# FFN hidden-layer matmuls moved from fp32 to a three-term fp16 high/low split, with on-chip per-row power-of-two scaling and transposition of W1

A Trainium2 kernel in raw Bass, reviewed for correctness before it was run.

## The reference

~~~python
import numpy as np
import jax
import jax.numpy as jnp
def _softmax(x, axis=-1):
    return jax.nn.softmax(x, axis=axis)
def _gelu(x):
    return jax.nn.gelu(x, approximate=True)
def _silu(x):
    return jax.nn.silu(x)
def _sigmoid(x):
    return jax.nn.sigmoid(x)
def _layernorm(x, axis=-1, eps=1e-05):
    m = jnp.mean(x, axis=axis, keepdims=True)
    v = jnp.var(x, axis=axis, keepdims=True)
    return (x - m) / jnp.sqrt(v + eps)
def _scatter_add(tgt, idx, src, axis=0):
    return tgt.at[idx].add(src)
def _segment_sum(src, seg, n):
    return jax.ops.segment_sum(src, seg, n)
kernel_name = 'mk_macaron_d1_jaxref_r8_658e68'
def setup_inputs(seed: int=0):
    np.random.seed(seed)
    _w = jnp.asarray
    def _L0_attn_setup():
        import jax, jax.numpy as jnp
        import numpy as np
        D_MODEL = 128
        N_HEADS = 16
        HEAD_DIM = D_MODEL // N_HEADS
        SCALE = HEAD_DIM ** (-0.5)
        def apply_rotary(x):
            seq_len = x.shape[-2]
            freqs = 10000.0 ** (jnp.arange(0, HEAD_DIM, 2.0, dtype=jnp.float32) / HEAD_DIM)
            t = jnp.arange(seq_len, dtype=jnp.float32)
            angles = t[:, None] * freqs[None, :]
            sin = jnp.sin(angles)[None, None]
            cos = jnp.cos(angles)[None, None]
            x1, x2 = (x[..., ::2], x[..., 1::2])
            return jnp.concatenate([x1 * cos - x2 * sin, x2 * cos + x1 * sin], axis=-1)
        key = jax.random.key(seed)
        ks = jax.random.split(key, 5)
        B, T = (2, 256)
        std = D_MODEL ** (-0.5)
        return {'x': jax.random.normal(ks[0], (B, T, D_MODEL), dtype=jnp.float32), 'qkv_w': jax.random.normal(ks[1], (D_MODEL, 3 * D_MODEL), dtype=jnp.float32) * std, 'qkv_b': jnp.zeros((3 * D_MODEL,), dtype=jnp.float32), 'out_w': jax.random.normal(ks[2], (D_MODEL, D_MODEL), dtype=jnp.float32) * std, 'out_b': jnp.zeros((D_MODEL,), dtype=jnp.float32)}
    _L0_attn_in = _L0_attn_setup()
    def _L0_ffn_setup():
        import jax, jax.numpy as jnp
        import numpy as np
        B, T, C = (4, 256, 128)
        E, F, K = (8, 256, 2)
        key = jax.random.key(seed)
        k0, k1, k2, k3 = jax.random.split(key, 4)
        s = lambda d: 1.0 / np.sqrt(d)
        x = jax.random.normal(k0, (B, T, C), dtype=jnp.float32)
        Wr = jax.random.normal(k1, (E, C), dtype=jnp.float32) * s(C)
        W1 = jax.random.normal(k2, (E, 2 * F, C), dtype=jnp.float32) * s(C)
        W2 = jax.random.normal(k3, (E, C, F), dtype=jnp.float32) * s(F)
        return {'x': x, 'Wr': Wr, 'W1': W1, 'W2': W2}
    _L0_ffn_in = _L0_ffn_setup()
    _d = {'L0_attn_x': _L0_attn_in['x'], 'L0_attn_qkv_w': _L0_attn_in['qkv_w'], 'L0_attn_qkv_b': _L0_attn_in['qkv_b'], 'L0_attn_out_w': _L0_attn_in['out_w'], 'L0_attn_out_b': _L0_attn_in['out_b'], 'L0_ffn_Wr': _L0_ffn_in['Wr'], 'L0_ffn_W1': _L0_ffn_in['W1'], 'L0_ffn_W2': _L0_ffn_in['W2']}
    _x0 = _d['L0_attn_x']
    _d['L0_attn_x'] = jax.random.normal(jax.random.fold_in(jax.random.key(seed), 1), (4, 1024, 128), dtype=_x0.dtype)
    del _x0
    return _d
def reference(L0_attn_x, L0_attn_qkv_w, L0_attn_qkv_b, L0_attn_out_w, L0_attn_out_b, L0_ffn_Wr, L0_ffn_W1, L0_ffn_W2):
    def _L0_attn_ref(x, qkv_w, qkv_b, out_w, out_b):
        import jax, jax.numpy as jnp
        import numpy as np
        D_MODEL = 128
        N_HEADS = 16
        HEAD_DIM = D_MODEL // N_HEADS
        SCALE = HEAD_DIM ** (-0.5)
        def apply_rotary(x):
            seq_len = x.shape[-2]
            freqs = 10000.0 ** (jnp.arange(0, HEAD_DIM, 2.0, dtype=jnp.float32) / HEAD_DIM)
            t = jnp.arange(seq_len, dtype=jnp.float32)
            angles = t[:, None] * freqs[None, :]
            sin = jnp.sin(angles)[None, None]
            cos = jnp.cos(angles)[None, None]
            x1, x2 = (x[..., ::2], x[..., 1::2])
            return jnp.concatenate([x1 * cos - x2 * sin, x2 * cos + x1 * sin], axis=-1)
        B, T, D = x.shape
        qkv = x @ qkv_w + qkv_b
        q, k, v = jnp.split(qkv, 3, axis=-1)
        def to_heads(a):
            return a.reshape(B, T, N_HEADS, HEAD_DIM).transpose(0, 2, 1, 3)
        q, k, v = (to_heads(q), to_heads(k), to_heads(v))
        q = apply_rotary(q)
        k = apply_rotary(k)
        scores = jnp.einsum('bhqd,bhkd->bhqk', q, k) * SCALE
        weights = jax.nn.softmax(scores, axis=-1)
        attn = jnp.einsum('bhqk,bhkd->bhqd', weights, v)
        attn = attn.transpose(0, 2, 1, 3).reshape(B, T, D)
        return attn @ out_w + out_b
    def _L0_ffn_ref(x, Wr, W1, W2):
        import jax, jax.numpy as jnp
        import numpy as np
        B, T, C = (4, 256, 128)
        E, F, K = (8, 256, 2)
        Bb, Tt, Cc = x.shape
        flat = x.reshape(-1, Cc)
        N = flat.shape[0]
        logits = flat @ Wr.T
        weights, ids = jax.lax.top_k(logits, K)
        weights = jax.nn.softmax(weights, axis=-1)
        rows = jnp.arange(N)[:, None]
        router_weights = jnp.zeros((N, E), dtype=flat.dtype).at[rows, ids].add(weights)
        h = jnp.einsum('nc,efc->nef', flat, W1)
        val, gate = (h[..., :F], h[..., F:])
        act = val * jax.nn.silu(gate)
        expert_outputs = jnp.einsum('nef,ecf->nec', act, W2)
        out = jnp.einsum('nec,ne->nc', expert_outputs, router_weights)
        return out.reshape(Bb, Tt, Cc)
    x = L0_attn_x
    x = x + 0.5 * _L0_ffn_ref(_layernorm(x, axis=-1), L0_ffn_Wr, L0_ffn_W1, L0_ffn_W2)
    x = x + _L0_attn_ref(_layernorm(x, axis=-1), L0_attn_qkv_w, L0_attn_qkv_b, L0_attn_out_w, L0_attn_out_b)
    x = x + 0.5 * _L0_ffn_ref(_layernorm(x, axis=-1), L0_ffn_Wr, L0_ffn_W1, L0_ffn_W2)
    return x
_drawn_inputs = setup_inputs
def setup_inputs(seed=0):
    import zlib
    import numpy as np
    out = dict(_drawn_inputs(seed))
    spreads = {'L0_attn_qkv_b': (0.0, 0.1), 'L0_attn_out_b': (0.0, 0.1)}
    factors = {}
    for name, (base, spread) in spreads.items():
        noise = np.random.default_rng([zlib.crc32(name.encode()), seed]).standard_normal(out[name].shape)
        drawn = base * np.exp(spread * noise) if base else spread * noise
        out[name] = jnp.asarray(drawn.astype(out[name].dtype))
    for name, factor in factors.items():
        out[name] = (out[name] * factor).astype(out[name].dtype)
    return out
~~~

## The kernel before

This version passed the check below.

Parts that the change does not touch are left out, as marked.

~~~python
from contextlib import ExitStack
import numpy as np
import concourse.bass as bass
from concourse import mybir
F32 = mybir.dt.float32
BF16 = mybir.dt.bfloat16
U32 = mybir.dt.uint32
I32 = mybir.dt.int32
ALU = mybir.AluOpType
ACT = mybir.ActivationFunctionType
AX_X = mybir.AxisListType.X
P = 128
B, T, D = 4, 1024, 128
H, HD = 16, 8
E, F = 8, 256
N = B * T
EPS = 1e-5
SCALE = float(HD) ** -0.5
CH = 512
TPC = CH // P
NCH = N // CH
CPB = T // CH
NH = B * H
KB = T // P
PARTS = 3
STACK = PARTS * PARTS * HD
FILLED = 96
ROWS = FILLED + PARTS
QG = T // 4
VW = 32
QSLOTS = 4
PSLOTS = 4
HALVES = 2 * KB
NEWTON = 3
def at_least(eng, sem, count):
    if isinstance(count, int) and count <= 0:
        return
    eng.wait_ge(sem, count)
class Order:
    def __init__(self, eng, sem):
        self.eng, self.sem, self.base, self.k = eng, sem, 0, 0
    def start(self, base):
        self.base, self.k = base, 0
# ... lines 44 to 46 left out
    def wait(self):
        self.eng.wait_ge(self.sem, self.base + self.k)
    def then(self, ins):
        self.mark(ins)
        self.wait()
def steps(eng, count, per, body):
    rounds = count // per
    for u in range(per):
        body(0, u)
    with eng.Fori(1, rounds - 1) as r:
        for u in range(per):
            body(r, u)
    for u in range(per):
        body(rounds - 1, u)
def build(nc, x_in, qkv_w, qkv_b, v_b, out_w, out_b, wr_t, w1_t, w2_t, cos_t, sin_t, out):
    q_stack = nc.dram_tensor("q_stack", (NH, PARTS, HD, T), BF16).ap()
    k_stack = nc.dram_tensor("k_stack", (NH, PARTS, HD, T), BF16).ap()
    o_parts = nc.dram_tensor("o_parts", (NH, P, QG), F32).ap()
    with ExitStack() as ctx:
        def sb(name, shape, dt=F32):
            return ctx.enter_context(nc.sbuf_tensor(name, shape, dt))
        def sem(name):
            return ctx.enter_context(nc.semaphore(name))
        w1 = sb("w1", [P, E, 2 * F])
        w2 = sb("w2", [P, E, F // P, D])
        wr = sb("wr", [P, E])
        wqkv = sb("wqkv", [P, 5, D])
        bqk = sb("bqk", [P, 4])
        bv = sb("bv", [P, D])
        wo = sb("wo", [P, D])
        bo = sb("bo", [P, D])
        cos = sb("cos", [P, T])
        sin = sb("sin", [P, T])
# ... lines 80 to 82 left out
        X = sb("X", [P, N // P, D])
        V = sb("V", [P, B, H, KB, HD])
        stats = sb("stats", [P, TPC, 6])
        mv = sb("mv", [P, TPC, 2])
        var = sb("var", [P, TPC])
        half_var = sb("half_var", [P, TPC])
        rstd = sb("rstd", [P, TPC])
        tmp = sb("tmp", [P, TPC])
        xn = sb("xn", [P, 2, TPC, D])
        xnT = sb("xnT", [P, 2, CH])
        x2n = sb("x2n", [P, TPC, D])
        x2T = sb("x2T", [P, CH])
        logits = sb("logits", [P, TPC, E])
        top = sb("top", [P, TPC, 8])
        top_id = sb("top_id", [P, TPC, 8], U32)
        top_idf = sb("top_idf", [P, TPC, 2])
        gap = sb("gap", [P, TPC])
        tanh_gap = sb("tanh_gap", [P, TPC])
        wt = sb("wt", [P, 2, TPC])
        pick = sb("pick", [P, 2, TPC, E])
# ... lines 103 to 109 left out
        Q = sb("Q", [P, QSLOTS, T], BF16)
        K = sb("K", [P, QSLOTS, T], BF16)
# ... lines 112 to 122 left out
        ps = ctx.enter_context(nc.psum_tensor("ps", [P, 8, 512], F32))
# ... lines 124 to 138 left out
        x_loaded = [sem("x_loaded0"), sem("x_loaded_rest")]
        consts_ready = sem("consts_ready")
        stacks_ready = sem("stacks_ready")
        pool_order = sem("pool_order")
        norm_order = sem("norm_order")
        route_order = sem("route_order")
        xn_ready = sem("xn_ready")
        xT_in_psum = sem("xT_in_psum")
        xnT_ready = sem("xnT_ready")
        logits_in_psum = sem("logits_in_psum")
        gap_ready = sem("gap_ready")
        tanh_ready = sem("tanh_ready")
        route_ready = sem("route_ready")
        gate_in_psum = sem("gate_in_psum")
        value_in_psum = sem("value_in_psum")
        silu_done = sem("silu_done")
        act_ready = sem("act_ready")
        y_in_psum = sem("y_in_psum")
        acc_done = sem("acc_done")
# ... lines 158 to 193 left out
        block = ctx.enter_context(nc.Block())
        @block.sync
        def _(sp):
            def load_x(c0, c1, done):
                sp.dma_start(X[:, TPC * c0:TPC * c1, :],
                             x_in[CH * c0:CH * c1, :].rearrange("(t p) d -> p t d", p=P)).then_inc(done, 16)
            load_x(0, 1, x_loaded[0])
            sp.dma_start(wr[:], wr_t).then_inc(router_loaded, 16)
            for e in range(E):
                sp.dma_start(w1[:, e, :], w1_t[:, e, :]).then_inc(expert_loaded[e], 16)
                sp.dma_start(w2[:, e, :, :], w2_t[:, e, :, :]).then_inc(expert_loaded[e], 16)
                if e == 0:
                    load_x(1, NCH, x_loaded[1])
            for where, weight in ((wqkv[:], qkv_w), (bqk[:], qkv_b), (bv[:], v_b.to_broadcast((P, D))), (wo[:], out_w),
                                  (bo[:], out_b.to_broadcast((P, D))), (cos[:], cos_t), (sin[:], sin_t)):
                sp.dma_start(where, weight).then_inc(w_loaded, 16)
            def store_parts(r, u):
                for w, stack in ((0, q_stack), (1, k_stack)):
                    sp.wait_ge(lo_ready, 4 * r + 2 * u + w + 1)
                    for i in range(PARTS):
                        dst = stack[bass.ds(r * H, H), i, :, u * CH:(u + 1) * CH]
                        sp.dma_start(dst, parts[:, w, i, :]).then_inc(stored[w], 16)
            for u in range(CPB):
                store_parts(0, u)
# ... lines 218 to 221 left out
            for w in range(2):
                sp.wait_ge(stored[w], 16 * PARTS * (NCH - 1))
            def load_head(r, u):
                n = QSLOTS * r + u
                at_least(sp, probs_used, KB * (n - QSLOTS + 1))
                q_part = q_stack[bass.ds(n, 1)].rearrange("n i d t -> n (i d) t").to_broadcast((PARTS, PARTS * HD, T))
                sp.dma_start(Q[0:STACK, u, :], q_part).then_inc(head_loaded[u], 16)
                for j in range(PARTS):
                    at = j * PARTS * HD
                    sp.dma_start(K[at:at + PARTS * HD, u, :],
                                 k_stack[bass.ds(n, 1), j, :, :].to_broadcast((PARTS, HD, T))).then_inc(head_loaded[u], 16)
            def load_mrow(r, u):
                n = QSLOTS * r + u
                sp.wait_ge(mrow_ready, n + 1)
                sp.dma_start(Q[FILLED:ROWS, u, :].rearrange("p (t c) -> p t c", t=KB),
                             mrow[:, u % 2, :]).then_inc(mrow_loaded[u], 16)
            def store_o(r, u):
                n = QSLOTS * r + u
                sp.wait_ge(ot_ready, n + 1)
                sp.dma_start(o_parts[bass.ds(n, 1)].rearrange("n p q -> (n p) q"), ot[:, u % 2, :]).then_inc(ot_stored[u % 2], 16)
            def later(r, u, by):
                return r + (u + by) // QSLOTS, (u + by) % QSLOTS
            sp.wait_ge(stacks_ready, 1)
            load_head(0, 0)
            load_head(0, 1)
# ... lines 247 to 249 left out
            for w in range(2):
                sp.wait_ge(stored[w], 16 * PARTS * NCH)
            def head(r, u, load=True, rows=True):
                if load:
                    load_head(*later(r, u, 3))
# ... lines 255 to 258 left out
            def load_att(r, u):
                c = CPB * r + u
                at_least(sp, proj_in_psum, c)
                for g in range(2):
                    src = o_parts[bass.ds(r * H, H)]
                    at = 32 * (2 * u + g)
                    sp.dma_start(att[:, g * QG:(g + 1) * QG], src[:, at:at + HD, :]).then_inc(att_loaded, 16)
                    sp.dma_start(den[:, g * QG:(g + 1) * QG], src[:, at + HD:at + 2 * HD, :]).then_inc(att_loaded, 16)
            for u in range(QSLOTS):
                head(0, u)
# ... lines 269 to 272 left out
            for u in range(QSLOTS):
                head(last, u, load=u < 1, rows=u < 3)
                if u == 2:
                    for s in range(2):
                        sp.wait_ge(ot_stored[s], 16 * (NH // 2 - 1))
                    load_att(0, 0)
            store_o(last, QSLOTS - 1)
            for s in range(2):
                sp.wait_ge(ot_stored[s], 16 * NH // 2)
            def store_out(c):
                sp.wait_ge(acc_done, E * (NCH + c + 1))
                row = c * CH
                sp.dma_start(out[bass.ds(row, CH), :].rearrange("(t p) d -> p t d", p=P),
# ... lines 286 to 293 left out
            for u in range(CPB):
                store_out(NCH - CPB + u)
            sp.wait_ge(out_stored, 16 * NCH)
        @block.gpsimd
        def _(pool):
# ... lines 299 to 302 left out
            for e in range(E):
                seq.then(nc.gpsimd.memset(expert_id[:, e:e + 1], float(e)))
            nc.gpsimd.tensor_copy(identb[:], ident[:]).then_inc(consts_ready, 1)
            seq.then(nc.gpsimd.memset(vh[:], 1.0))
            seq.then(nc.gpsimd.memset(Q[64:96, :, :], 0.0))
# ... lines 308 to 310 left out
            def split(r, u):
                for w in range(2):
                    z = 4 * r + 2 * u + w
                    pool.wait_ge(rot_ready, z + 1)
                    at_least(pool, mid_ready, z - 1)
                    nc.gpsimd.tensor_tensor(qf[:, w, :], rot[:, w, 0, :], rot[:, w, 1, :], ALU.add).then_inc(rot_sum, 1)
                    pool.wait_ge(rot_sum, z + 1)
                    pool.wait_ge(hi_ready, z + 1)
                    nc.gpsimd.tensor_tensor(rest[:, w, :], qf[:, w, :], parts[:, w, 0, :], ALU.subtract).then_inc(rest_ready, 1)
                    pool.wait_ge(rest_ready, z + 1)
                    pool.wait_ge(mid_ready, z + 1)
                    nc.gpsimd.tensor_tensor(parts[:, w, 2, :], rest[:, w, :], parts[:, w, 1, :], ALU.subtract).then_inc(lo_ready, 1)
            steps(pool, NCH, CPB, split)
            PER = 4
            order0 = seq.base + seq.k
            def max_parts(r, u):
# ... lines 327 to 337 left out
                seq.then(nc.gpsimd.tensor_copy(mparts[:, s, 1, :], negm[:, 1, :]))
                nc.gpsimd.tensor_tensor(mparts[:, s, 2, :], negm[:, 1, :], mparts[:, s, 1, :], ALU.subtract).then_inc(mparts_ready, 1)
            def v_head(r, u):
                n = QSLOTS * r + u
# ... lines 342 to 347 left out
            pool.wait_ge(stacks_ready, 1)
            def head(r, u):
                v_head(r, u)
                max_parts(r, u)
            steps(pool, NH, QSLOTS, head)
        @block.scalar
        def _(sc):
            def xT_copy(p, k, bank=tpsum):
                sc.wait_ge(xT_in_psum, p + 1)
                at_least(sc, value_in_psum, 2 * E * (p - 1))
                nc.scalar.activation(xnT[:, k, :], bank, ACT.Copy).then_inc(xnT_ready, 1)
            def x2T_copy(c):
                sc.wait_ge(x2T_in_psum, c + 1)
                at_least(sc, v_in_psum, c)
                nc.scalar.activation(x2T[:], tpsum, ACT.Copy).then_inc(x2T_ready, 1)
            def hi_part(c, w):
                sc.wait_ge(rot_sum, 2 * c + w + 1)
                at_least(sc, stored[w], 16 * PARTS * c)
                nc.scalar.activation(parts[:, w, 0, :], qf[:, w, :], ACT.Copy).then_inc(hi_ready, 1)
            def mid_part(c, w):
                sc.wait_ge(rest_ready, 2 * c + w + 1)
                nc.scalar.activation(parts[:, w, 1, :], rest[:, w, :], ACT.Copy).then_inc(mid_ready, 1)
            def tanh_of_gap(p):
                sc.wait_ge(gap_ready, p + 1)
                nc.scalar.activation(tanh_gap[:], gap[:], ACT.Tanh, scale=0.5).then_inc(tanh_ready, 1)
            def ffn_chunk(p, k, more, back):
                for e in range(E):
                    for j in range(2):
                        a = 2 * (E * p + e) + j
                        sc.wait_ge(gate_in_psum, a + 1)
                        at_least(sc, act_ready, a - 1)
                        nc.scalar.activation(sg[:, j, :], hid[2 * j], ACT.Silu).then_inc(silu_done, 1)
                    if back is not None:
                        if e == 2:
                            x2T_copy(back)
                        if e == 4:
                            hi_part(back, 0)
                        if e == 5:
                            mid_part(back, 0)
                            hi_part(back, 1)
                        if e == 6:
                            mid_part(back, 1)
                    if more and e == 5:
                        xT_copy(p + 1, 1 - k)
                    if more and e == 7:
                        tanh_of_gap(p + 1)
            def ffn(p0, with_qkv):
                def chunk(c, u, more=True, back=True):
                    ffn_chunk(p0 + c, u, more, c - 1 if back and with_qkv else None)
                chunk(0, 0, back=False)
                chunk(1, 1)
                with sc.Fori(1, NCH // CPB - 1) as r:
                    for u in range(CPB):
                        chunk(CPB * r + u, u)
                chunk(NCH - 2, 0)
                chunk(NCH - 1, 1, more=False)
            xT_copy(0, 0)
            tanh_of_gap(0)
            ffn(0, True)
            x2T_copy(NCH - 1)
            for w in range(2):
                hi_part(NCH - 1, w)
                mid_part(NCH - 1, w)
            def mrow_copy(r, u):
                n = QSLOTS * r + u
                sc.wait_ge(mT_in_psum, n + 1)
                if not (isinstance(r, int) and r == 0 and u < 2):
                    back = (u - 2) % QSLOTS
                    sc.wait_ge(mrow_loaded[back], 16 * (r + (1 if u >= 2 else 0)))
                nc.scalar.activation(mrow[:, u % 2, :], mpsum[u % 2], ACT.Copy).then_inc(mrow_ready, 1)
            def o_copy(r, u):
                n = QSLOTS * r + u
                sc.wait_ge(probs_used, KB * (n + 1))
                if not (isinstance(r, int) and r == 0 and u < 2):
                    sc.wait_ge(ot_stored[u % 2], 16 * (2 * r + u // 2))
                nc.scalar.activation(ot[:, u % 2, :], opsum[u % 2], ACT.Copy).then_inc(ot_ready, 1)
            def head(r, u, more=True, first=False):
                n = QSLOTS * r + u
                for kb in range(KB):
                    g = KB * n + kb
                    sc.wait_ge(scores_in_psum, g + 1)
                    at_least(sc, probs_used, g - PSLOTS + 1)
                    nc.scalar.activation(probs[:, kb % PSLOTS, :], score[kb % 2].rearrange("p a b -> p (a b)"),
                                         ACT.Exp, scale=SCALE).then_inc(probs_ready, 1)
                    if kb == 2 and not first:
                        o_copy(r + (u - 1) // QSLOTS, (u - 1) % QSLOTS)
# ... lines 434 to 447 left out
            ffn(NCH, False)
        @block.tensor
        def _(pe):
            def transposes(xs, bank=tpsum):
                for t in range(TPC):
                    last = nc.tensor.transpose(bank[:, t * P:(t + 1) * P], xs[:, t, :], ident[:])
                return last
            def x_transposes(p, k, rotated, bank=tpsum):
                pe.wait_ge(xn_ready, p + 1)
                at_least(pe, rot_ready, 2 * rotated)
                at_least(pe, xnT_ready, p)
                transposes(xn[:, k, :, :], bank).then_inc(xT_in_psum, 1)
            def x2_transposes(c):
                pe.wait_ge(x2n_ready, c + 1)
                at_least(pe, rot_ready, 2 * c)
                transposes(x2n).then_inc(x2T_in_psum, 1)
            def q_or_k(c, w):
                pe.wait_ge(x2T_ready, c + 1)
                if w:
                    pe.wait_ge(rot_ready, 2 * c + 1)
                else:
                    at_least(pe, route_ready, c)
                for i, bank in enumerate((mpsum_all, tpsum)):
                    last = nc.tensor.matmul(bank, wqkv[:, 2 * w + i, :], x2T[:], start=True, stop=True)
                last.then_inc(qk_in_psum, 1)
            def values(c):
                pe.wait_ge(rot_ready, 2 * c + 2)
                for t in range(TPC):
                    last = nc.tensor.matmul(mpsum_all[:, t * P:(t + 1) * P], x2T[:, t * P:(t + 1) * P], wqkv[:, 4, :],
                                            start=True, stop=True)
                last.then_inc(v_in_psum, 1)
            def router(p, k, valued, bank=rpsum):
                pe.wait_ge(xnT_ready, p + 1)
                at_least(pe, v_ready, valued)
                at_least(pe, gap_ready, p)
                for t in range(TPC):
                    last = nc.tensor.matmul(bank[:, t, :], xnT[:, k, t * P:(t + 1) * P], wr[:], start=True, stop=True)
                last.then_inc(logits_in_psum, 1)
            def expert_out(m, e):
                pe.wait_ge(act_ready, 2 * m + 2)
                at_least(pe, acc_done, m - 1)
                s = e % 2
                for t in range(TPC):
                    for j in range(2):
                        last = nc.tensor.matmul(ypsum[s][:, t, :], act[:, s, j, t * P:(t + 1) * P], w2[:, e, j, :],
                                                start=(j == 0), stop=(j == 1))
                last.then_inc(y_in_psum, 1)
            def out_projection(c, bank=tpsum):
                pe.wait_ge(attn_ready, c + 1)
                for t in range(TPC):
                    last = nc.tensor.matmul(bank[:, t * P:(t + 1) * P], attn[:, t * P:(t + 1) * P], wo[:], start=True, stop=True)
                last.then_inc(proj_in_psum, 1)
            def ffn_chunk(p, k, first, more, back, proj, loads):
                done = 0 if back is None else back + 1
                for e in range(E):
                    m = E * p + e
                    if loads:
                        pe.wait_ge(expert_loaded[e], 32)
                    for j in range(2):
                        a = 2 * m + j
                        at_least(pe, silu_done, a - 1)
                        nc.tensor.matmul(hid[2 * j], w1[:, e, F + j * P:F + (j + 1) * P], xnT[:, k, :],
                                         start=True, stop=True).then_inc(gate_in_psum, 1)
                        at_least(pe, act_ready, a - 1)
                        nc.tensor.matmul(hid[2 * j + 1], w1[:, e, j * P:(j + 1) * P], xnT[:, k, :],
                                         start=True, stop=True).then_inc(value_in_psum, 1)
                    if not (first and e == 0):
                        expert_out(m - 1, (e - 1) % E)
                    if proj is not None and e == 2:
                        out_projection(proj)
                    if back is not None:
                        if e == 2:
                            x2_transposes(back)
                        if e == 3:
                            q_or_k(back, 0)
                        if e == 4:
                            q_or_k(back, 1)
                        if e == 5:
                            values(back)
                    if more and e == 5:
                        x_transposes(p + 1, 1 - k, done)
                    if more and e == 6:
                        router(p + 1, 1 - k, done)
            def ffn(p0, attended):
                def chunk(c, u, first=False, more=True, loads=False):
                    back = None if attended or first else c - 1
                    ffn_chunk(p0 + c, u, first, more, back, c + 1 if attended and more else None, loads)
                if not attended:
                    x_transposes(p0, 0, 0)
                    router(p0, 0, 0)
                chunk(0, 0, first=True, loads=not attended)
                if not attended:
                    pe.wait_ge(w_loaded, 16 * 7)
                chunk(1, 1)
                with pe.Fori(1, NCH // CPB - 1) as r:
                    for u in range(CPB):
                        chunk(CPB * r + u, u)
                chunk(NCH - 2, 0)
                chunk(NCH - 1, 1, more=False)
                expert_out(E * (p0 + NCH) - 1, E - 1)
# ... lines 548 to 553 left out
            values(NCH - 1)
            pe.wait_ge(silu_done, 2 * E * NCH)
            pe.wait_ge(act_ready, 2 * E * NCH)
            pe.wait_ge(acc_done, E * NCH)
            pe.wait_ge(v_ready, NCH)
            def max_scores(r, u, t, half):
# ... lines 560 to 563 left out
                nc.tensor.matmul(maxps[half], Q[0:FILLED, u, t * P:(t + 1) * P],
                                 K[0:FILLED, u, half * CH:(half + 1) * CH], start=True, stop=True).then_inc(max_in_psum, 1)
            def max_transpose(r, u):
                n = QSLOTS * r + u
# ... lines 568 to 597 left out
            max_transpose(0, 0)
            def head(r, u, maxes=True, row=True, first=False, early=False):
                for kb in range(KB):
                    for j in range(2):
# ... lines 602 to 623 left out
                head(NH // QSLOTS - 1, u, maxes=u < 2, row=u < 3, early=u == 3)
            for kb in (KB - 2, KB - 1):
                weigh_values(NH // QSLOTS - 1, QSLOTS - 1, kb)
            pe.wait_ge(ot_ready, NH)
            pe.wait_ge(mrow_ready, NH)
            pe.wait_ge(gap_ready, NCH + 1)
            ffn(NCH, True)
        @block.vector
        def _(dve):
            norm, picks = Order(dve, norm_order), Order(dve, route_order)
            LN_OPS = 2 * TPC + 4 + 3 * NEWTON
            ROUTE_OPS = 3 * TPC + 4
            def tile_of(c, t):
                return bass.ds(c * TPC + t, 1)
            def flat(c, t):
                return X[:, tile_of(c, t), :].rearrange("p a d -> p (a d)")
            def norm_stats(i, c):
                norm.start(i * LN_OPS)
                alone(dve)
                for t in range(TPC):
                    norm.mark(nc.vector.bn_stats(stats[:, t, :], flat(c, t)))
                norm.wait()
                alone(dve)
                for t in range(TPC):
                    norm.mark(nc.vector.bn_aggr(mv[:, t, :], stats[:, t, :]))
                norm.wait()
                norm.then(nc.vector.tensor_scalar(var[:], mv[:, :, 1], EPS, None, ALU.add))
                norm.mark(nc.vector.tensor_scalar(half_var[:], var[:], -0.5, None, ALU.mult))
# ... lines 652 to 654 left out
                for _ in range(NEWTON):
                    norm.then(nc.vector.tensor_tensor(tmp[:], rstd[:], rstd[:], ALU.mult))
                    norm.then(nc.vector.tensor_tensor(tmp[:], tmp[:], half_var[:], ALU.mult))
                    norm.then(nc.vector.scalar_tensor_tensor(out=rstd[:], in0=tmp[:], scalar=1.5, in1=rstd[:],
                                                             op0=ALU.add, op1=ALU.mult))
                assert norm.k == LN_OPS, (norm.k, LN_OPS)
            def norm_apply(c, to, ready):
                for t in range(TPC):
                    last = nc.vector.tensor_scalar(to[:, t, :], flat(c, t), mv[:, t, 0:1], rstd[:, t:t + 1],
                                                   ALU.subtract, ALU.mult)
                last.then_inc(ready, 1)
            def norm1(c, p, k):
                at_least(dve, xT_in_psum, p - 1)
                norm_apply(c, xn[:, k, :, :], xn_ready)
            def norm2(c):
                at_least(dve, x2T_in_psum, c)
                norm_apply(c, x2n, x2n_ready)
            def find_top(p, bank=rpsum):
                picks.start(p * ROUTE_OPS)
                dve.wait_ge(logits_in_psum, p + 1)
                picks.then(nc.vector.tensor_copy(logits[:], bank))
                alone(dve)
                for t in range(TPC):
                    picks.mark(nc.vector.max(top[:, t, :], logits[:, t, :]))
                picks.wait()
                nc.vector.tensor_tensor(gap[:], top[:, :, 0], top[:, :, 1], ALU.subtract).then_inc(gap_ready, 1)
                alone(dve)
                for t in range(TPC):
                    picks.mark(nc.vector.max_index(top_id[:, t, :], top[:, t, :], logits[:, t, :]))
                picks.wait()
                picks.mark(nc.vector.tensor_copy(top_idf[:], top_id[:, :, 0:2]))
            def route(p, k):
# ... lines 687 to 691 left out
                for t in range(TPC):
# ... lines 693 to 695 left out
                    picks.mark(last)
                picks.wait()
                assert picks.k == ROUTE_OPS, (picks.k, ROUTE_OPS)
                nc.vector.tensor_tensor(rw[:, k, :, :], pick[:, 0, :, :], pick[:, 1, :, :], ALU.add).then_inc(route_ready, 1)
                dve.wait_ge(route_ready, p + 1)
            def gated(f, e):
                for j in range(2):
                    m = E * f + e
                    a = 2 * m + j
                    dve.wait_ge(value_in_psum, a + 1)
                    dve.wait_ge(silu_done, a + 1)
                    at_least(dve, y_in_psum, m - 1)
                    nc.vector.tensor_tensor(act[:, e % 2, j, :], hid[2 * j + 1], sg[:, j, :], ALU.mult).then_inc(act_ready, 1)
            def accumulate(m, e, c, k):
                dve.wait_ge(y_in_psum, m + 1)
                at_least(dve, acc_done, m)
                for t in range(TPC):
                    xt = X[:, tile_of(c, t), :].rearrange("p a d -> p (a d)")
                    last = nc.vector.scalar_tensor_tensor(out=xt, in0=ypsum[e % 2][:, t, :], scalar=rw[:, k, t, e:e + 1],
                                                          in1=xt, op0=ALU.mult, op1=ALU.add)
                last.then_inc(acc_done, 1)
            def invert_denominator(c, half):
                at = slice(half * QG, (half + 1) * QG)
                if half == 0:
                    dve.wait_ge(att_loaded, 64 * (c + 1))
                nc.vector.reciprocal(rden[:, at], den[:, at]).then_inc(add_order, 1)
            def norm_attention(c):
                dve.wait_ge(add_order, 3 * c + 2)
                at_least(dve, proj_in_psum, c)
                nc.vector.tensor_tensor(attn[:], att[:], rden[:], ALU.mult).then_inc(attn_ready, 1)
            def add_attention(c, bank=tpsum):
                dve.wait_ge(proj_in_psum, c + 1)
                xs = X[:, bass.ds(c * TPC, TPC), :].rearrange("p t d -> p (t d)")
                nc.vector.tensor_tensor(xs, bank, xs, ALU.add).then_inc(add_order, 1)
                dve.wait_ge(add_order, 3 * c + 3)
            def rotate(c, u, w):
# ... lines 732 to 750 left out
                last.then_inc(bias_added, 1)
            def ffn_chunk(p0, r, u, first=False, more=True, route_now=True):
                c = CPB * r + u
                p, k = p0 + c, u
                attended = p0 > 0
                back = not attended and not first
                rb, ub = (r, 0) if u else (r - 1, 1)
                for e in range(E):
                    gated(p, e)
                    if e > 0:
                        accumulate(E * p + e - 1, e - 1, c, k)
                    elif not first:
                        accumulate(E * p - 1, E - 1, c - 1, 1 - k)
                    if e == 0:
                        if route_now:
                            route(p, k)
                        if attended and more:
                            invert_denominator(c + 1, 0)
                        if back:
# ... lines 770 to 783 left out
                    if e == 4 and more and attended:
                        norm1(c + 1, p + 1, 1 - k)
                    if e == 3 and back:
                        rotate(c - 1, ub, 0)
                    if e == 4 and back:
                        rotate(c - 1, ub, 1)
                        add_bias(c - 1)
                    if e == 5 and back:
                        keep_values(c - 1, rb, ub)
                    if e == 7 and more:
                        find_top(p + 1)
            def ffn(p0):
                rounds = NCH // CPB
                ffn_chunk(p0, 0, 0, first=True, route_now=False)
                if p0 == 0:
                    dve.wait_ge(w_loaded, 16 * 7)
                ffn_chunk(p0, 0, 1)
                with dve.Fori(1, rounds - 1) as r:
                    for u in range(CPB):
                        ffn_chunk(p0, r, u)
                ffn_chunk(p0, rounds - 1, 0)
                ffn_chunk(p0, rounds - 1, 1, more=False)
                accumulate(E * (p0 + NCH) - 1, E - 1, NCH - 1, 1)
            dve.wait_ge(x_loaded[0], 16)
            dve.wait_ge(consts_ready, 1)
            norm_stats(0, 0)
            norm1(0, 0, 0)
            find_top(0)
            route(0, 0)
            dve.wait_ge(x_loaded[1], 16)
            ffn(0)
            last_chunk = NCH - 1
            dve.wait_ge(acc_done, E * NCH)
            norm_stats(2 * NCH - 1, last_chunk)
            norm2(last_chunk)
            rotate(last_chunk, 1, 0)
            rotate(last_chunk, 1, 1)
            keep_values(last_chunk, B - 1, 1)
            add_bias(last_chunk)
            dve.wait_ge(bias_added, NCH)
            def head_max(r, u):
                n = QSLOTS * r + u
                at_least(dve, mparts_ready, n - 1)
                for t in range(KB):
                    for j in range(2):
                        dve.wait_ge(max_in_psum, 2 * (KB * n + t) + j + 1)
                        nc.vector.tensor_reduce(mx[:, u % 2, j, t:t + 1], maxps[j], AX_X, ALU.max).then_inc(max_read, 1)
                dve.wait_ge(max_read, 2 * KB * (n + 1))
                nc.vector.tensor_tensor(mx[:, u % 2, 0, :], mx[:, u % 2, 0, :], mx[:, u % 2, 1, :], ALU.max)\
                    .then_inc(max_ready, 1)
            steps(dve, NH, QSLOTS, head_max)
            invert_denominator(0, 0)
            invert_denominator(0, 1)
            norm_attention(0)
            add_attention(0, early_t)
            norm_stats(2 * NCH, 0)
            norm1(0, NCH, 0)
            find_top(NCH, early_r)
            route(NCH, 0)
            ffn(NCH)
_IN = ["x_in", "qkv_w", "qkv_b", "v_b", "out_w", "out_b", "wr_t", "w1_t", "w2_t", "cos_t", "sin_t"]
def rotary_tables():
    half = HD // 2
    freq = (np.float32(10000.0) ** (np.arange(0, HD, 2, dtype=np.float32) / np.float32(HD))).astype(np.float32)
    angle = (np.arange(T, dtype=np.float32)[None, :] * freq[:, None]).astype(np.float64)
    c, s = np.cos(angle).astype(np.float32), np.sin(angle).astype(np.float32)
    cos_t = np.tile(np.concatenate([c, c]), (H, 1))
    sin_t = np.tile(np.concatenate([-s, s]), (H, 1))
    assert cos_t.shape == (H * 2 * half, T)
    return np.ascontiguousarray(cos_t), np.ascontiguousarray(sin_t)
def kernel(L0_attn_x, L0_attn_qkv_w, L0_attn_qkv_b, L0_attn_out_w, L0_attn_out_b, L0_ffn_Wr, L0_ffn_W1, L0_ffn_W2):
# ... lines 855 to 862 left out
    cos_t, sin_t = rotary_tables()
    arrays = {
        "x_in": np.asarray(L0_attn_x).reshape(N, D),
        "qkv_w": w[:, columns].reshape(D, 5, D),
        "qkv_b": b[columns[:4 * D]].reshape(4, D).T,
        "v_b": b[2 * D:].reshape(1, D),
        "out_w": np.asarray(L0_attn_out_w),
        "out_b": np.asarray(L0_attn_out_b).reshape(1, D),
        "wr_t": np.asarray(L0_ffn_Wr).T,
        "w1_t": np.asarray(L0_ffn_W1).transpose(2, 0, 1),
        "w2_t": np.asarray(L0_ffn_W2).reshape(E, D, F // P, P).transpose(3, 0, 2, 1),
        "cos_t": cos_t,
        "sin_t": sin_t,
    }
    arrays = {name: np.ascontiguousarray(a) for name, a in arrays.items()}
    nc = bacc.Bacc("TRN2", target_bir_lowering=False, num_devices=1)
    args = [nc.dram_tensor(name, arrays[name].shape, F32, kind="ExternalInput").ap() for name in _IN]
    out = nc.dram_tensor("out", (N, D), F32, kind="ExternalOutput").ap()
    build(nc, *args, out)
# ... lines 882 to 884 left out
~~~

## The change

The two FFN passes spend most of their tensor-engine time on the W1 matmuls, which ran in fp32. This version writes each operand as an fp16 high part plus an fp16 low part and sums hi·hi, hi·lo and lo·hi in PSUM, which keeps close to fp32 accuracy at 16-bit matmul speed. W1 is loaded by rows, and each row is scaled by a power of two so that its maximum lies in [2^14, 2^15). The rows are then transposed on the tensor engine and split, one expert ahead of use, during the first chunk. The scales are undone inside the Silu activation and in the gating multiply.

~~~diff
--- before.py
+++ after.py
@@ -3,8 +3,9 @@
 import concourse.bass as bass
 from concourse import mybir
 F32 = mybir.dt.float32
 BF16 = mybir.dt.bfloat16
+F16 = mybir.dt.float16
 U32 = mybir.dt.uint32
 I32 = mybir.dt.int32
 ALU = mybir.AluOpType
 ACT = mybir.ActivationFunctionType
@@ -14,8 +15,12 @@
 H, HD = 16, 8
 E, F = 8, 256
 N = B * T
 EPS = 1e-5
+BLK = 2 * F // P
+X_SCALE = 2.0 ** 11
+W_EXP = 14
+TINY = 2.0 ** -99
 SCALE = float(HD) ** -0.5
 CH = 512
 TPC = CH // P
 NCH = N // CH
@@ -30,8 +35,9 @@
 VW = 32
 QSLOTS = 4
 PSLOTS = 4
 HALVES = 2 * KB
+W_OPS = 5
 NEWTON = 3
 def at_least(eng, sem, count):
     if isinstance(count, int) and count <= 0:
         return
@@ -57,18 +63,25 @@
         for u in range(per):
             body(r, u)
     for u in range(per):
         body(rounds - 1, u)
-def build(nc, x_in, qkv_w, qkv_b, v_b, out_w, out_b, wr_t, w1_t, w2_t, cos_t, sin_t, out):
+def build(nc, x_in, qkv_w, qkv_b, v_b, out_w, out_b, wr_t, w1_in, w2_t, cos_t, sin_t, out):
     q_stack = nc.dram_tensor("q_stack", (NH, PARTS, HD, T), BF16).ap()
     k_stack = nc.dram_tensor("k_stack", (NH, PARTS, HD, T), BF16).ap()
     o_parts = nc.dram_tensor("o_parts", (NH, P, QG), F32).ap()
     with ExitStack() as ctx:
         def sb(name, shape, dt=F32):
             return ctx.enter_context(nc.sbuf_tensor(name, shape, dt))
         def sem(name):
             return ctx.enter_context(nc.semaphore(name))
-        w1 = sb("w1", [P, E, 2 * F])
+        w1_rows = sb("w1_rows", [P, E, BLK, D])
+        w1_scaled = sb("w1_scaled", [P, 2, BLK, D])
+        row_max = sb("row_max", [P, E, BLK])
+        row_pow = sb("row_pow", [P, E, BLK])
+        w_scale = sb("w_scale", [P, E, BLK])
+        unscale = sb("unscale", [P, E, BLK])
+        w1_hi = sb("w1_hi", [P, E, 2 * F], F16)
+        w1_lo = sb("w1_lo", [P, E, 2 * F], F16)
         w2 = sb("w2", [P, E, F // P, D])
         wr = sb("wr", [P, E])
         wqkv = sb("wqkv", [P, 5, D])
         bqk = sb("bqk", [P, 4])
@@ -89,8 +102,10 @@
         rstd = sb("rstd", [P, TPC])
         tmp = sb("tmp", [P, TPC])
         xn = sb("xn", [P, 2, TPC, D])
         xnT = sb("xnT", [P, 2, CH])
+        x_hi = sb("x_hi", [P, 2, CH], F16)
+        x_lo = sb("x_lo", [P, 2, CH], F16)
         x2n = sb("x2n", [P, TPC, D])
         x2T = sb("x2T", [P, CH])
         logits = sb("logits", [P, TPC, E])
         top = sb("top", [P, TPC, 8])
@@ -144,8 +159,15 @@
         route_order = sem("route_order")
         xn_ready = sem("xn_ready")
         xT_in_psum = sem("xT_in_psum")
         xnT_ready = sem("xnT_ready")
+        x_hi_ready = sem("x_hi_ready")
+        x_lo_ready = sem("x_lo_ready")
+        w_order = sem("w_order")
+        w_scaled = sem("w_scaled")
+        wT_in_psum = sem("wT_in_psum")
+        w_hi_ready = sem("w_hi_ready")
+        w_lo_ready = sem("w_lo_ready")
         logits_in_psum = sem("logits_in_psum")
         gap_ready = sem("gap_ready")
         tanh_ready = sem("tanh_ready")
         route_ready = sem("route_ready")
@@ -199,9 +221,9 @@
                              x_in[CH * c0:CH * c1, :].rearrange("(t p) d -> p t d", p=P)).then_inc(done, 16)
             load_x(0, 1, x_loaded[0])
             sp.dma_start(wr[:], wr_t).then_inc(router_loaded, 16)
             for e in range(E):
-                sp.dma_start(w1[:, e, :], w1_t[:, e, :]).then_inc(expert_loaded[e], 16)
+                sp.dma_start(w1_rows[:, e, :, :], w1_in[e].rearrange("(k p) c -> p k c", p=P)).then_inc(expert_loaded[e], 16)
                 sp.dma_start(w2[:, e, :, :], w2_t[:, e, :, :]).then_inc(expert_loaded[e], 16)
                 if e == 0:
                     load_x(1, NCH, x_loaded[1])
             for where, weight in ((wqkv[:], qkv_w), (bqk[:], qkv_b), (bv[:], v_b.to_broadcast((P, D))), (wo[:], out_w),
@@ -353,10 +375,23 @@
         @block.scalar
         def _(sc):
             def xT_copy(p, k, bank=tpsum):
                 sc.wait_ge(xT_in_psum, p + 1)
+                at_least(sc, logits_in_psum, p - 1)
+                nc.scalar.activation(xnT[:, k, :], bank, ACT.Copy).then_inc(xnT_ready, 1)
                 at_least(sc, value_in_psum, 2 * E * (p - 1))
-                nc.scalar.activation(xnT[:, k, :], bank, ACT.Copy).then_inc(xnT_ready, 1)
+                nc.scalar.activation(x_hi[:, k, :], bank, ACT.Copy, scale=X_SCALE).then_inc(x_hi_ready, 1)
+            def scale_rows(e):
+                sc.wait_ge(w_order, W_OPS * (e + 1))
+                sc.wait_ge(expert_loaded[e], 32)
+                at_least(sc, wT_in_psum, e - 1)
+                for k in range(BLK):
+                    last = nc.scalar.activation(w1_scaled[:, e % 2, k, :], w1_rows[:, e, k, :], ACT.Copy,
+                                                scale=w_scale[:, e, k:k + 1])
+                last.then_inc(w_scaled, 1)
+            def w_hi_part(e):
+                sc.wait_ge(wT_in_psum, e + 1)
+                nc.scalar.activation(w1_hi[:, e, :], mpsum_all, ACT.Copy).then_inc(w_hi_ready, 1)
             def x2T_copy(c):
                 sc.wait_ge(x2T_in_psum, c + 1)
                 at_least(sc, v_in_psum, c)
                 nc.scalar.activation(x2T[:], tpsum, ACT.Copy).then_inc(x2T_ready, 1)
@@ -369,15 +404,20 @@
                 nc.scalar.activation(parts[:, w, 1, :], rest[:, w, :], ACT.Copy).then_inc(mid_ready, 1)
             def tanh_of_gap(p):
                 sc.wait_ge(gap_ready, p + 1)
                 nc.scalar.activation(tanh_gap[:], gap[:], ACT.Tanh, scale=0.5).then_inc(tanh_ready, 1)
-            def ffn_chunk(p, k, more, back):
+            def ffn_chunk(p, k, more, back, weights):
                 for e in range(E):
+                    if weights and e < E - 1:
+                        scale_rows(e + 1)
                     for j in range(2):
                         a = 2 * (E * p + e) + j
                         sc.wait_ge(gate_in_psum, a + 1)
                         at_least(sc, act_ready, a - 1)
-                        nc.scalar.activation(sg[:, j, :], hid[2 * j], ACT.Silu).then_inc(silu_done, 1)
+                        nc.scalar.activation(sg[:, j, :], hid[2 * j], ACT.Silu,
+                                             scale=unscale[:, e, 2 + j:3 + j]).then_inc(silu_done, 1)
+                    if weights and e < E - 1:
+                        w_hi_part(e + 1)
                     if back is not None:
                         if e == 2:
                             x2T_copy(back)
                         if e == 4:
@@ -391,18 +431,20 @@
                         xT_copy(p + 1, 1 - k)
                     if more and e == 7:
                         tanh_of_gap(p + 1)
             def ffn(p0, with_qkv):
-                def chunk(c, u, more=True, back=True):
-                    ffn_chunk(p0 + c, u, more, c - 1 if back and with_qkv else None)
-                chunk(0, 0, back=False)
+                def chunk(c, u, more=True, back=True, weights=False):
+                    ffn_chunk(p0 + c, u, more, c - 1 if back and with_qkv else None, weights)
+                chunk(0, 0, back=False, weights=with_qkv)
                 chunk(1, 1)
                 with sc.Fori(1, NCH // CPB - 1) as r:
                     for u in range(CPB):
                         chunk(CPB * r + u, u)
                 chunk(NCH - 2, 0)
                 chunk(NCH - 1, 1, more=False)
             xT_copy(0, 0)
+            scale_rows(0)
+            w_hi_part(0)
             tanh_of_gap(0)
             ffn(0, True)
             x2T_copy(NCH - 1)
             for w in range(2):
@@ -454,10 +496,18 @@
                 return last
             def x_transposes(p, k, rotated, bank=tpsum):
                 pe.wait_ge(xn_ready, p + 1)
                 at_least(pe, rot_ready, 2 * rotated)
-                at_least(pe, xnT_ready, p)
+                at_least(pe, x_lo_ready, p)
                 transposes(xn[:, k, :, :], bank).then_inc(xT_in_psum, 1)
+            def w_transposes(e):
+                pe.wait_ge(w_scaled, e + 1)
+                at_least(pe, w_lo_ready, e)
+                if e > 0:
+                    pe.wait_ge(gap_ready, 1)
+                for k in range(BLK):
+                    last = nc.tensor.transpose(mpsum_all[:, k * P:(k + 1) * P], w1_scaled[:, e % 2, k, :], ident[:])
+                last.then_inc(wT_in_psum, 1)
             def x2_transposes(c):
                 pe.wait_ge(x2n_ready, c + 1)
                 at_least(pe, rot_ready, 2 * c)
                 transposes(x2n).then_inc(x2T_in_psum, 1)
@@ -479,8 +529,10 @@
             def router(p, k, valued, bank=rpsum):
                 pe.wait_ge(xnT_ready, p + 1)
                 at_least(pe, v_ready, valued)
                 at_least(pe, gap_ready, p)
+                if isinstance(p, int) and p < 2:
+                    pe.wait_ge(w_lo_ready, 1 if p == 0 else E)
                 for t in range(TPC):
                     last = nc.tensor.matmul(bank[:, t, :], xnT[:, k, t * P:(t + 1) * P], wr[:], start=True, stop=True)
                 last.then_inc(logits_in_psum, 1)
             def expert_out(m, e):
@@ -496,22 +548,29 @@
                 pe.wait_ge(attn_ready, c + 1)
                 for t in range(TPC):
                     last = nc.tensor.matmul(bank[:, t * P:(t + 1) * P], attn[:, t * P:(t + 1) * P], wo[:], start=True, stop=True)
                 last.then_inc(proj_in_psum, 1)
+            def hidden(bank, e, at, k):
+                for n, (w, x) in enumerate(((w1_hi, x_hi), (w1_hi, x_lo), (w1_lo, x_hi))):
+                    last = nc.tensor.matmul(bank, w[:, e, at:at + P], x[:, k, :], start=(n == 0), stop=(n == 2))
+                return last
             def ffn_chunk(p, k, first, more, back, proj, loads):
                 done = 0 if back is None else back + 1
                 for e in range(E):
                     m = E * p + e
+                    if e == 0:
+                        pe.wait_ge(x_lo_ready, p + 1)
                     if loads:
                         pe.wait_ge(expert_loaded[e], 32)
+                        pe.wait_ge(w_lo_ready, e + 1)
                     for j in range(2):
                         a = 2 * m + j
                         at_least(pe, silu_done, a - 1)
-                        nc.tensor.matmul(hid[2 * j], w1[:, e, F + j * P:F + (j + 1) * P], xnT[:, k, :],
-                                         start=True, stop=True).then_inc(gate_in_psum, 1)
+                        hidden(hid[2 * j], e, F + j * P, k).then_inc(gate_in_psum, 1)
                         at_least(pe, act_ready, a - 1)
-                        nc.tensor.matmul(hid[2 * j + 1], w1[:, e, j * P:(j + 1) * P], xnT[:, k, :],
-                                         start=True, stop=True).then_inc(value_in_psum, 1)
+                        hidden(hid[2 * j + 1], e, j * P, k).then_inc(value_in_psum, 1)
+                    if loads and e < E - 1:
+                        w_transposes(e + 1)
                     if not (first and e == 0):
                         expert_out(m - 1, (e - 1) % E)
                     if proj is not None and e == 2:
                         out_projection(proj)
@@ -533,8 +592,9 @@
                     back = None if attended or first else c - 1
                     ffn_chunk(p0 + c, u, first, more, back, c + 1 if attended and more else None, loads)
                 if not attended:
                     x_transposes(p0, 0, 0)
+                    w_transposes(0)
                     router(p0, 0, 0)
                 chunk(0, 0, first=True, loads=not attended)
                 if not attended:
                     pe.wait_ge(w_loaded, 16 * 7)
@@ -629,9 +689,9 @@
             pe.wait_ge(gap_ready, NCH + 1)
             ffn(NCH, True)
         @block.vector
         def _(dve):
-            norm, picks = Order(dve, norm_order), Order(dve, route_order)
+            norm, picks, weights = Order(dve, norm_order), Order(dve, route_order), Order(dve, w_order)
             LN_OPS = 2 * TPC + 4 + 3 * NEWTON
             ROUTE_OPS = 3 * TPC + 4
             def tile_of(c, t):
                 return bass.ds(c * TPC + t, 1)
@@ -662,8 +722,29 @@
                 for t in range(TPC):
                     last = nc.vector.tensor_scalar(to[:, t, :], flat(c, t), mv[:, t, 0:1], rstd[:, t:t + 1],
                                                    ALU.subtract, ALU.mult)
                 last.then_inc(ready, 1)
+            def x_lo_part(p, k, bank=tpsum):
+                dve.wait_ge(x_hi_ready, p + 1)
+                at_least(dve, value_in_psum, 2 * E * (p - 1))
+                nc.vector.scalar_tensor_tensor(out=x_lo[:, k, :], in0=bank, scalar=X_SCALE, in1=x_hi[:, k, :],
+                                               op0=ALU.mult, op1=ALU.subtract).then_inc(x_lo_ready, 1)
+            def row_scales(e):
+                weights.start(e * W_OPS)
+                dve.wait_ge(expert_loaded[e], 32)
+                weights.then(nc.vector.tensor_reduce(row_max[:, e, :], w1_rows[:, e, :, :], AX_X, ALU.max,
+                                                     apply_absolute_value=True))
+                weights.then(nc.vector.tensor_scalar(row_max[:, e, :], row_max[:, e, :], TINY, None, ALU.max))
+                weights.then(nc.vector.tensor_scalar(row_pow[:, e, :].bitcast(I32), row_max[:, e, :].bitcast(I32),
+                                                     0x7F800000, None, ALU.bitwise_and))
+                weights.then(nc.vector.tensor_scalar(w_scale[:, e, :].bitcast(I32), row_pow[:, e, :].bitcast(I32), -1.0,
+                                                     float((2 * 127 + W_EXP) << 23), ALU.mult, ALU.add))
+                weights.then(nc.vector.tensor_scalar(unscale[:, e, :], row_pow[:, e, :], 2.0 ** -W_EXP / X_SCALE, None,
+                                                     ALU.mult))
+                assert weights.k == W_OPS, (weights.k, W_OPS)
+            def w_lo_part(e):
+                dve.wait_ge(w_hi_ready, e + 1)
+                nc.vector.tensor_tensor(w1_lo[:, e, :], mpsum_all, w1_hi[:, e, :], ALU.subtract).then_inc(w_lo_ready, 1)
             def norm1(c, p, k):
                 at_least(dve, xT_in_psum, p - 1)
                 norm_apply(c, xn[:, k, :, :], xn_ready)
             def norm2(c):
@@ -704,9 +785,11 @@
                     a = 2 * m + j
                     dve.wait_ge(value_in_psum, a + 1)
                     dve.wait_ge(silu_done, a + 1)
                     at_least(dve, y_in_psum, m - 1)
-                    nc.vector.tensor_tensor(act[:, e % 2, j, :], hid[2 * j + 1], sg[:, j, :], ALU.mult).then_inc(act_ready, 1)
+                    nc.vector.scalar_tensor_tensor(out=act[:, e % 2, j, :], in0=hid[2 * j + 1],
+                                                   scalar=unscale[:, e, j:j + 1], in1=sg[:, j, :],
+                                                   op0=ALU.mult, op1=ALU.mult).then_inc(act_ready, 1)
             def accumulate(m, e, c, k):
                 dve.wait_ge(y_in_psum, m + 1)
                 at_least(dve, acc_done, m)
                 for t in range(TPC):
@@ -756,8 +839,12 @@
                 back = not attended and not first
                 rb, ub = (r, 0) if u else (r - 1, 1)
                 for e in range(E):
                     gated(p, e)
+                    if first and not attended and e < E - 1:
+                        w_lo_part(e + 1)
+                        if e < E - 2:
+                            row_scales(e + 2)
                     if e > 0:
                         accumulate(E * p + e - 1, e - 1, c, k)
                     elif not first:
                         accumulate(E * p - 1, E - 1, c - 1, 1 - k)
@@ -789,8 +876,10 @@
                         rotate(c - 1, ub, 1)
                         add_bias(c - 1)
                     if e == 5 and back:
                         keep_values(c - 1, rb, ub)
+                    if e == 6 and more:
+                        x_lo_part(p + 1, 1 - k)
                     if e == 7 and more:
                         find_top(p + 1)
             def ffn(p0):
                 rounds = NCH // CPB
@@ -807,9 +896,13 @@
             dve.wait_ge(x_loaded[0], 16)
             dve.wait_ge(consts_ready, 1)
             norm_stats(0, 0)
             norm1(0, 0, 0)
+            row_scales(0)
+            x_lo_part(0, 0)
+            w_lo_part(0)
             find_top(0)
+            row_scales(1)
             route(0, 0)
             dve.wait_ge(x_loaded[1], 16)
             ffn(0)
             last_chunk = NCH - 1
@@ -837,12 +930,13 @@
             norm_attention(0)
             add_attention(0, early_t)
             norm_stats(2 * NCH, 0)
             norm1(0, NCH, 0)
+            x_lo_part(NCH, 0, early_t)
             find_top(NCH, early_r)
             route(NCH, 0)
             ffn(NCH)
-_IN = ["x_in", "qkv_w", "qkv_b", "v_b", "out_w", "out_b", "wr_t", "w1_t", "w2_t", "cos_t", "sin_t"]
+_IN = ["x_in", "qkv_w", "qkv_b", "v_b", "out_w", "out_b", "wr_t", "w1_in", "w2_t", "cos_t", "sin_t"]
 def rotary_tables():
     half = HD // 2
     freq = (np.float32(10000.0) ** (np.arange(0, HD, 2, dtype=np.float32) / np.float32(HD))).astype(np.float32)
     angle = (np.arange(T, dtype=np.float32)[None, :] * freq[:, None]).astype(np.float64)
@@ -868,9 +962,9 @@
         "v_b": b[2 * D:].reshape(1, D),
         "out_w": np.asarray(L0_attn_out_w),
         "out_b": np.asarray(L0_attn_out_b).reshape(1, D),
         "wr_t": np.asarray(L0_ffn_Wr).T,
-        "w1_t": np.asarray(L0_ffn_W1).transpose(2, 0, 1),
+        "w1_in": np.asarray(L0_ffn_W1),
         "w2_t": np.asarray(L0_ffn_W2).reshape(E, D, F // P, P).transpose(3, 0, 2, 1),
         "cos_t": cos_t,
         "sin_t": sin_t,
     }
~~~

## The check

The check is the build for the chip, then a run in the instruction-level simulator with its race detector on. The run must end, and the outputs must be finite and agree with the reference within bounds. The ways it can end:

A. it passes
B. a data race: two accesses to the same memory (SBUF, PSUM or DRAM) that nothing orders, a PSUM bank conflict among them
C. a semaphore race: a wait that different increments can meet, or an increment or clear that is not ordered with a wait and can change what the wait sees
D. deadlock or hang: instructions wait on each other for ever, whether the build finds the cycle, the simulator stops, or the run times out
E. NaN or inf turns up in an output or on the way
F. wrong values: finite, but they differ from the reference by more than the check allows
G. a read of memory that was never written or still holds another tile's data, or an access out of bounds
H. the build refuses the kernel: no space, an operand or instruction that the hardware rules do not allow, or a check of the builder such as low-precision accumulation
I. the chip stops the program with an error

## The review, before the run

The main risks are the longer life of two PSUM banks, `tpsum` and `mpsum_all`, and the new three-engine pipeline in chunk 0.

**`tpsum`.**
- After `x_transposes(p)`, ACT reads it twice (`xnT`, `x_hi`). DVE then reads it in `x_lo_part`, behind `dve.wait_ge(x_hi_ready, p + 1)`.
- The next writers are `x2_transposes` or `out_projection` at e == 2 of chunk p. Both follow `pe.wait_ge(x_lo_ready, p + 1)` at e == 0.
- The next `x_transposes` waits `at_least(pe, x_lo_ready, p)`. PE writes nothing to the bank in e == 6 and 7, so the late read is safe.
- Count: `x_lo_part(0)` plus seven from chunks 0..6 gives 8 = NCH, which `x_transposes(NCH)` needs.

**`mpsum_all`, chunk 0.**
- `w_transposes(e)` waits `w_lo_ready` ≥ e, and for e > 0 `gap_ready` ≥ 1, so the router logits have been read.
- ACT reads after `wT_in_psum` ≥ e+1, and DVE after `w_hi_ready` ≥ e+1.
- `router(0)` waits `w_lo_ready` ≥ 1 and `router(1)` waits ≥ 8. The later q/k writes follow `x2n_ready`, which DVE gives after those reads.

**Deadlock, chunk 0.**
- Startup: DVE `row_scales(0)` → ACT `scale_rows(0)` → PE `w_transposes(0)` → ACT `w_hi_part(0)` → DVE `w_lo_part(0)` → PE `router(0)` → DVE `find_top(0)`. Each engine's program order agrees.
- Steady state: `scale_rows(e+1)` needs `w_order` ≥ 5(e+2). `row_scales(1)` precedes the FFN, and `row_scales(e+2)` runs in DVE step e.
- At e = 6, PE issues `w_transposes(7)` before `router(1)`. DVE reaches `w_lo_part(7)` after `gated(0, 6)`, which needs only earlier PE work and ACT's Silu of expert 6. There is no cycle.
- `x_lo_part(p+1)` at e == 6 needs ACT's copy at e == 5, which needs PE's e == 5. This is also acyclic.

**SBUF reuse.**
- `x_hi` and `x_lo` slots wait `value_in_psum` ≥ 2E(p−1), so chunks up to p−2 are finished.
- `xnT` is now read only by the router, and `logits_in_psum` ≥ p−1 covers router p−2.
- `w1_scaled` has two slots, and `wT_in_psum` ≥ e−1 covers transpose e−2.
- `unscale[:, e]` is complete at `w_order` 5(e+1). ACT waits for that in `scale_rows(e)` before the Silu of expert e, and DVE waits through `weights.then`.
- PE sees `w1_hi` and `x_hi` transitively through DVE's `w_lo_ready` and `x_lo_ready`.

**Layout.** `"(k p) c -> p k c"` puts row k·128+p on partition p, block k. The transposes put block k in columns k·128 onward. Value uses blocks j and gate uses 2+j, matching `unscale[:, e, j:j + 1]` and `unscale[:, e, 2 + j:3 + j]`.

**Numerics.**
- For a row maximum just below 0.25 the exponent field is 124, and (268−124)<<23 is 2^17. The scaled maximum is below 2^15, inside fp16 range.
- The constant 268·2^23 exceeds int32, but the Trainium skill's VectorE page says the engine computes in fp32 internally. Every term is a short multiple of 2^23, so the arithmetic is exact and the result fits int32.
- Normalised x is at most √128 ≈ 11.3, so 2048·x is below 23200.
- `unscale` is 2^(e−25), the exact inverse of the combined scale. The dropped lo·lo term is about 2^-22 relative. Routing still uses fp32 `xnT`.

**PSUM and operand rules.** `hidden` opens and closes each group within one bank, with nothing interleaved in that bank. The new DVE operations have at most one PSUM input each, as the skill's PSUM page requires.

**Space.** The change adds about 24.5 KiB per partition. An estimate of the whole is near 186 KiB, under the roughly 208 KiB usable.

**Least trusted.** `x_lo_part(NCH, 0, early_t)` deserves the least trust, because the definitions of `early_t` and `early_r` are not shown. If they shared a bank, `router(NCH)`, gated by `xnT_ready`, could overwrite it before DVE's read. `early_t` fills a whole bank and two maximum banks are idle by then, so sharing is unlikely. PE's wait for `x_lo_ready` ≥ NCH+1 covers the reuse that follows. The int immediate `0x7F800000` and `apply_absolute_value=True` come next.

Chances: A 0.84, B 0.05, C 0.01, D 0.02, E 0.01, F 0.03, G 0.01, H 0.03, I 0.00.

Forecast: A

## The result

The version passed the check.

## Why

The version before passed the same check, so the burden lies on the new paths. No run with a part left out is shown. What follows is read from the code, and the pass agrees with it.

**`tpsum` now has a third read.** ACT copies it to `xnT` and `x_hi`, and then DVE reads it in `x_lo_part` behind `dve.wait_ge(x_hi_ready, p + 1)`. PE returns to the bank in `x2_transposes` or `out_projection` at e == 2, after `pe.wait_ge(x_lo_ready, p + 1)` at e == 0 of the same chunk. The next `x_transposes` waits `at_least(pe, x_lo_ready, p)`. The e == 0 wait also guards the operand: without it `hidden` could read `x_lo` before DVE wrote it, since the router waits for `xnT_ready` and not for `x_lo_ready`.

**`mpsum_all` carries the weight transposes.** ACT reads each one after `wT_in_psum`, and DVE after `w_hi_ready`. The next `w_transposes(e)` overwrites it after `at_least(pe, w_lo_ready, e)`. That wait does not stand alone: inside chunk 0 PE has already passed the same count in `pe.wait_ge(w_lo_ready, e + 1)` at the top of the step that issues `w_transposes(e + 1)`. The logits are guarded by `pe.wait_ge(gap_ready, 1)` on one side and by `pe.wait_ge(w_lo_ready, 1 if p == 0 else E)` on the other.

**The chunk 0 pipeline does not close a cycle.** The tightest step is the last weight. At e == 6 PE issues `w_transposes(7)` before `expert_out(5, 5)` and `router(1)`. DVE reaches `w_lo_part(7)` after `gated(0, 6)`, which needs `y_in_psum` ≥ 5. PE reached that count with expert 4's output at e == 5. ACT's `scale_rows(7)` needs `w_order` ≥ 40, which DVE supplies in step e == 5 through `row_scales(7)`.

**Slots.** `x_hi` and `x_lo` have two slots each. The wait for `value_in_psum` ≥ 2E(p−1) covers chunks up to p−2. `xnT` lost its W1 matmul readers and keeps the router, so its wait became `logits_in_psum` ≥ p−1.

**Scaling is exact.** For exponent field f, `w_scale` has field 268 − f, which is 2^(14−e) for a row maximum in [2^e, 2^(e+1)). `unscale` is 2^(e−25), which removes both 2^14 and `X_SCALE`. `TINY` gives f = 28, hence a field of 240, which is still a finite float, and an `unscale` of 2^-124, which is still normal. A zero row without it would produce field 268, which does not fit.

**Low parts stay representable.** Scaled rows lie below 2^15 and scaled x below 23200. The fp16 rounding error there is at most 8, and the low part keeps that remainder, itself rounded to fp16. Swapping `j` and `2 + j` in the two `unscale` slices would have mixed the value and gate scales and given wrong results wherever the two powers differ.

**Not settled.** The pass gives neither the size of the error nor the speed. It also does not show the definitions of `early_t` and `early_r`. It shows that the check accepted their use in `x_lo_part(NCH, 0, early_t)` and `find_top(NCH, early_r)`.

## On a chip

Nothing shown is a run on a chip. The exponent arithmetic rests on the Trainium skill's page on the VectorE performance modes, which says the engine computes in fp32 internally. How a chip treats the constant above int32 range on a bitcast operand, and whether fp16 low parts near zero match the simulator, is not run.

## The review in hindsight

The forecast was right. The deciding step was to follow each longer-lived PSUM bank from PE through ACT to DVE and back to PE's next write. Counting chunk 0 up to `w_transposes(7)` and `w_lo_part(7)` completed it.

One argument was weaker than it needed to be. The review wrote that "The later q/k writes follow `x2n_ready`, which DVE gives after those reads", which leans on where `norm2` is called, in lines left out above. A shorter reason is in view: PE has already passed `w_lo_ready` ≥ 8 at `router(1)` and again at e == 7 of chunk 0, before any `q_or_k`.

The space figure of about 186 KiB was an estimate that the visible lines cannot confirm. The added 24.5 KiB does follow from the shapes. The doubt about `early_t` was fairly placed, and the pass answers it only in outcome.

## What to carry to other kernels

When a change adds a later reader to a PSUM bank, find every writer that comes next and check that it is ordered, directly or through other waits, after each reader, the new last one included. When work is fetched one step ahead inside an unrolled chunk, count the final step with real semaphore values on every engine. For power-of-two scaling done on exponent bits, check the zero row and both ends of the range, for the scale and for its inverse.
